# A change to a kernel

A Trainium2 kernel in raw Bass. Each change is traced through the code before it is run; then its result is given, and at the end why.

## The inputs

From the reference program:

~~~python
kernel_name = 'mk_cond_resid_d2_seqx_r2_319e91'
~~~

The reference program's inputs, by name, type and shape:

~~~text
x: float32 [8, 512, 2048]
itok_B_6_15: int32 [8]
itok_B_0_23: int32 [8]
L0_cond_base_weight: float32 [2048, 2048]
L0_cond_base_bias: float32 [2048]
L0_cond_lora_A_w: float32 [32, 16, 2048]
L0_cond_lora_B_w: float32 [32, 2048, 16]
L1_cond_W: float32 [2048, 2048]
L1_cond_b: float32 [2048]
L1_cond_lora_As: float32 [32, 2048, 16]
L1_cond_lora_Bs: float32 [32, 16, 2048]
~~~

## The kernel

This version passes the check below. Parts that the changes do not touch are left out, as marked.

~~~python
import concourse.bass as bass
from concourse import mybir
from contextlib import ExitStack
P = 128
PRODUCTS = (
    ("M5", ((0, 0), (0, 1)), +1, ((1, 1),), 0, (((0, 0), -1), ((0, 1), +1))),
    ("M3", ((0, 0),), 0, ((0, 1), (1, 1)), -1, (((0, 1), +1), ((1, 1), +1))),
    ("M2", ((1, 0), (1, 1)), +1, ((0, 0),), 0, (((1, 0), +1), ((1, 1), -1))),
    ("M4", ((1, 1),), 0, ((1, 0), (0, 0)), -1, (((0, 0), +1), ((1, 0), +1))),
    ("M1", ((0, 0), (1, 1)), +1, ((0, 0), (1, 1)), +1, (((0, 0), +1), ((1, 1), +1))),
    ("M7", ((0, 1), (1, 1)), -1, ((1, 0), (1, 1)), +1, (((0, 0), +1),)),
    ("M6", ((1, 0), (0, 0)), -1, ((0, 0), (0, 1)), +1, (((1, 1), +1),)),
)
NPROD = len(PRODUCTS)
M5, M3, M2, M4, M1, M7, M6 = range(NPROD)
# ... lines 16 to 22 stand in the diff
DOWN = {M5: (1, 0), M3: (1, 1), M2: (0, 0), M4: (0, 1)}
DOWN_ORDER = (M5, M3, M2, M4)
DOWN_AT, A_SPLIT_AT = (1, 3), 8
DOWN_LATE, A_SPLIT_LATE = (5, 7), 12
A_HALF = {0: 1, 1: 0}
def two_layer_lora_kernel(nc, x_t, ids0, ids1, w0_t, w1_t, bias0, bias1,
                          lora_a0, lora_a1, lora_b0, lora_b1, out_t):
    fp32, f32r, i32 = mybir.dt.float32, mybir.dt.float32r, mybir.dt.int32
# ... lines 31 to 33 left out
    BATCH, KT, _, T = x_t.shape
    MT = w0_t.shape[0]
    DIM = KT * P
    SLOTS, RANK, _ = lora_b0.shape
    MH = MT // 2
    KH = KT // 2
    KS = KH // 2
    SW = KS * P
    R2 = 2 * RANK
    QUADS = P // R2
    TT = T // P
    STEPS = MH * 2
    RAW = 4
    RAW2 = 3
    RING = 3
# ... lines 49 to 54 stand in the diff
    NQ = NPL * NPROD
    NG = NQ * STEPS
    GROUPS = KT // 4
    PAIRS = [(2 * mp + mm, h) for mp in range(MH // 2) for h in range(2) for mm in range(2)]
    FOURS = [(4 * mq + mm, h) for mq in range(MH // 4) for h in range(2) for mm in range(4)]
    def order(q):
        return PAIRS if q == 0 else FOURS
    def freed(q, h):
        return max(j for j, (_, hh) in enumerate(order(q)) if hh == h)
    def finished(q, m):
        return order(q).index((m, 1))
# ... lines 66 to 79 left out
    def evict_at(q, m):
        return 1 + (UP_AFTER[q % NPROD][m] if q % NPROD in (M4, M3) else finished(q, m))
# ... lines 82 to 89 left out
    def b_unit(q, m):
        pl, i = divmod(q, NPROD)
        return ((pl - PRE) * len(UPS) + UPS.index(i)) * MH + m
    def b_units_at(g, table):
        out = []
        for q in (g // STEPS, g // STEPS + 1):
            if PRE * NPROD <= q < NQ and q % NPROD in UP:
                out += [(q, m) for m in range(MH) if q * STEPS + table[q % NPROD][m] == g]
        return out
# ... lines 99 to 103 left out
    def x_tiles_at(g, at, first=None):
# ... lines 105 to 112 left out
        per = [KH * (len(pr[3]) == 2) for pr in PRODUCTS]
        return pl * sum(per) + sum(per[:i])
    SUM_TILES = [q * KH + k for q in range(NQ) if len(PRODUCTS[q % NPROD][3]) == 2 for k in range(KH)]
    def is_sum_w(g):
        return len(PRODUCTS[(g // STEPS) % NPROD][1]) == 2
    SUM_STEPS = [0]
    for g in range(NG):
        SUM_STEPS.append(SUM_STEPS[-1] + is_sum_w(g))
    B_AFTER, E_AFTER, Q_AFTER = (0, 1), 3, (5, 6)
    TBANKS = 2
    E_USE, Q_USE = 4, 5
    T_USES = Q_USE + 4
    TURN_AT = ((0, (-1, -1, 0, 0)), (1, (1, 1, 2, 2)), (4, (3, 3, 4, 4)), (2, (5, 5, 6, 6)), (5, (7, 7, 8, 8)),
               (3, (9, 9, 10, 10)), (6, (11, 11, 12, 12)), (7, (13, 14, 15, 15)))
    PARTS = [(pair, mg, at) for pair, ats in TURN_AT for mg, at in zip((0, 2, 1, 3), ats)]
    NPART = len(PARTS)
    PART_OF = {p[:2]: n for n, p in enumerate(PARTS)}
    PARTS_AT = {g: [n for n, p in enumerate(PARTS) if p[2] == g] for g in range(-1, STEPS)}
    PIN, PRAW = 4, 4
    PART_G_AT = [max(at + 2, 1) for _, _, at in PARTS]
    PART_ENDS = {max(n for n, p in enumerate(PARTS) if p[0] == pair): pair for pair, _, _ in PARTS}
    def parts_split(g):
        return [n for n in range(2, NPART) if PART_G_AT[n] == g + 1]
# ... lines 136 to 140 left out
    def x_bank(ns):
        return ns % 2 if ns < KH else ns % XS
    def x_bank_before(ns):
        return ns - 2 if ns < KH else ns - XS
    ctx = ExitStack()
    with ctx:
# ... lines 147 to 152 left out
        def sem(name):
            return ctx.enter_context(nc.semaphore(name))
        v_t = nc.dram_tensor("v_t", (KT, P, DIM), fp32).ap()
        wc_t = nc.dram_tensor("wc_t", (MT, P, DIM), fp32).ap()
        b0t_t = nc.dram_tensor("b0t_t", (P, KT * P), fp32).ap()
        ag_t = nc.dram_tensor("ag_t", (BATCH, P, KT * RANK), fp32).ap()
        pb_t = nc.dram_tensor("pb_t", (3, BATCH, R2, DIM // 2), fp32).ap()
# ... lines 160 to 163 left out
        x_in = sb("x_in", [P, 4, KH, T])
# ... lines 165 to 171 left out
        a_split = sb("a_split", [P, KH, QUADS, R2], f32r)
        a_raw = sb("a_raw", [P, 2, KT, RANK])
        b_raw = sb("b_raw", [P, 2, P])
        b_split = sb("b_split", [P, 2, P], f32r)
        h_split = sb("h_split", [P, 2, T], f32r)
        q_half = sb("q_half", [P, T // 2])
# ... lines 178 to 180 left out
        h_bias = sb("h_bias", [P, BATCH])
        ids = sb("ids", [1, 2, BATCH], i32)
        def over(name, shape, dt, first, byte=0):
            return nc.alloc_sbuf_tensor_at(name, shape, dt, offset=home[first] + byte)
        K1 = 1024
        a_lo = over("a_lo", [P, KH, P], f32r, "a_raw")
        c_acc = over("c_acc", [P, 2, T], fp32, "h_split")
        b_half0 = over("b_half0", [P, KH * P], fp32, "a_raw")
        b_half1 = over("b_half1", [P, KH * P], fp32, "a_split")
        a1_raw = over("a1_raw", [P, BATCH, KT, RANK], fp32, "x_in", 16 * K1)
        b0_rows = over("b0_rows", [P, DIM], fp32, "c_out", 24 * K1)
        b0t_raw = over("b0t_raw", [P, KT, P], fp32, "c_out", 4 * K1)
        b0t_hi = over("b0t_hi", [P, KT, P + 2], f32r, "c_out", 20 * K1 + 256)
        b0t_lo = over("b0t_lo", [P, KT, P + 2], f32r, "c_out", 12 * K1)
        mask = over("mask", [P, P], fp32, "xop_hi", 18 * K1)
        e_bd = over("e_bd", [P, P], fp32, "xop_hi", 18 * K1 + 512)
        e_hi = over("e_hi", [P, P], f32r, "xop_hi", 19 * K1)
        e_lo = over("e_lo", [P, P], f32r, "xop_hi", 19 * K1 + 512)
        e_col = over("e_col", [P, 1], fp32, "q_half")
        b1_rows = over("b1_rows", [P, DIM], fp32, "x_in", 24 * K1)
        b1_hi = over("b1_hi", [P, DIM], f32r, "c_out", 4 * K1)
        b1_lo = over("b1_lo", [P, DIM], f32r, "x_in", 16 * K1)
        q_rows = over("q_rows", [P, DIM], fp32, "c_out", 24 * K1)
        qd_rows = over("qd_rows", [P, DIM // 2], fp32, "c_out", 12 * K1)
        b1d_rows = over("b1d_rows", [P, DIM // 2], fp32, "xop_lo", 16 * K1)
        a1_hi = over("a1_hi", [P, KT, BATCH, RANK], f32r, "x_in", 32 * K1)
        a1_lo = over("a1_lo", [P, KT, BATCH, RANK], f32r, "x_in", 40 * K1)
        w0_part = over("w0_part", [P, PIN, 4, 2 * P], fp32, "x_in")
        v_part = over("v_part", [P, PRAW, 2, SW], fp32, "c_out", 32 * K1)
        vp_hi = over("vp_hi", [P, 2, 2, SW], f32r, "c_out", 48 * K1)
        vp_lo = over("vp_lo", [P, 2, 2, SW], f32r, "c_out", 56 * K1)
        g_row = [over("g_row0", [P, T], fp32, "h_split"), over("g_row1", [P, T], fp32, "w_second", 4 * K1),
                 over("g_row2", [P, T], fp32, "w_second"), over("g_row3", [P, T], fp32, "w_second", 2 * K1)]
# ... lines 214 to 220 stand in the diff
        t_bank = x_sum[0:2]
        part_bank = [acc[2], x_sum[2]]
        part_g = acc[3]
        ident_made = sem("ident_made")
        mask_made = sem("mask_made")
        h_bias_zero = sem("h_bias_zero")
        b0_loaded = sem("b0_loaded")
# ... lines 228 to 235 left out
        b0t_stored = sem("b0t_stored")
        b1_hi_ready = sem("b1_hi_ready")
        b1_lo_ready = sem("b1_lo_ready")
        b1d_ready = sem("b1d_ready")
        e_masked = sem("e_masked")
        e_hi_ready = sem("e_hi_ready")
        e_lo_ready = sem("e_lo_ready")
# ... lines 243 to 250 stand in the diff
        h_bias_loaded = sem("h_bias_loaded")
        part_loaded = [sem(f"part_loaded{i}") for i in range(PIN)]
        part_filled = sem("part_filled")
        part_copied = sem("part_copied")
        part_stored = [sem(f"part_stored{i}") for i in range(PRAW)]
        vp_hi_ready = sem("vp_hi_ready")
        vp_lo_ready = sem("vp_lo_ready")
        gp_done = sem("gp_done")
        gp_copied = sem("gp_copied")
        g_turned = sem("g_turned")
# ... lines 261 to 273 left out
        step_done = sem("step_done")
        up_done = sem("up_done")
        c_updated = sem("c_updated")
        c_diag_done = sem("c_diag_done")
        a_pre_loaded = sem("a_pre_loaded")
        a_pre_summed = sem("a_pre_summed")
        a_loaded = sem("a_loaded")
# ... lines 281 to 287 stand in the diff
        h_hi_ready = sem("h_hi_ready")
        h_lo_ready = sem("h_lo_ready")
        q_loaded = sem("q_loaded")
        p_added = sem("p_added")
        p_stored = sem("p_stored")
        c_zeroed = sem("c_zeroed")
        c_scaled = sem("c_scaled")
# ... lines 295 to 304 left out
            return as_tiles(ap) if pl < PRE else ap
        def x_of(pl, b, k):
            return x_pre[:, b, :, k, :] if pl < PRE else x_in[:, b, k, :]
        def by_columns(pl, b):
            return pl < PRE and (pl, b // 2) != (0, 0)
        def c_of(pl, b, m):
            return c_pre[:, b, :, m, :] if by_columns(pl, b) else shaped(pl, c_out[:, b, m, :])
# ... lines 312 to 317 stand in the diff
            dh, th = PRODUCTS[q % NPROD][3][which]
            pl = q // NPROD
            eng.wait_ge(x_loaded[block_no(dh, th)], (pl + 1) * 16 * KH)
            if pl < PRE and dh == pl:
                eng.wait_ge(u_diag_added, u_diag_count(pl, th))
        def u_diag_count(pl, th):
            return (pl * 2 + (1 - th) + 1) * TT
        def c_diag_count(blk, m):
            return ((0, 1), (0, 0), (1, 0), (1, 1)).index(blk) * TT + m % TT + 1
        U_DIAG_AT = {(0, M5, 10): (0, 1), (0, M3, 1): (0, 0), (0, M6, 3): (1, 1), (1, M2, 2): (1, 0)}
# ... lines 328 to 338 left out
        def f(ap):
            return ap.bitcast(fp32)
# ... lines 341 to 344 left out
        def a_copies(v, which):
            half = a_half(v) if v % 2 else 1 - a_half(v)
            return (a_raw[:, which, half * KH:(half + 1) * KH, :].rearrange("p k (o r) -> p k o r", o=1)
                    .broadcast_to([P, KH, QUADS, RANK]))
# ... lines 349 to 352 left out
        A_SPLIT_IN = {M5: 1, M3: 2, M2: 3, M6: 4}
# ... lines 354 to 362 left out
        def p_add_at(g, late):
            for e, at in enumerate(P_ADD_AT):
                q, j = divmod(g - late - at, STEPS)
                pl, i = divmod(q, NPROD)
                if j == 0 and 0 <= pl < PRE and i in (M3, M4):
                    return pl * 2 + 1 - DOWN[i][0], e
            return None
        C_ADD = [((1, 1), M5, tuple(range(8, 16))), ((0, 1), M3, tuple(range(0, 16, 2))),
                 ((0, 0), M4, tuple(range(8, 16))), ((1, 0), M6, tuple(range(1, 9)))], [
                 ((0, 1), M3, tuple(range(0, 16, 2))), ((1, 1), M4, tuple(range(0, 8))),
                 ((0, 0), M4, tuple(range(8, 16))), ((1, 0), M6, tuple(range(1, 9)))]
        C_TURN_AT = ((M7, 2), (M6, 11))
        def scale_at(g):
            q, j = divmod(g, STEPS)
            pl, i = divmod(q, NPROD)
            for n, (_, at, slots) in enumerate(C_ADD[pl] if pl < PRE else ()):
                if at == i and j in slots:
                    return (pl * 4 + n) * KH + slots.index(j)
# ... lines 381 to 386 left out
        def _(sp):
# ... lines 388 to 394 left out
            def store_part(n):
                pair, mg, _ = PARTS[n]
                sp.wait_ge(part_copied, 2 * n + 2)
                sp.dma_start(v_t[2 * pair:2 * pair + 2, :, mg * SW:(mg + 1) * SW].rearrange("d p n -> p d n"),
                             v_part[:, n % PRAW, :, :]).then_inc(part_stored[n % PRAW], 16)
            def adapter_of(layer, b):
                return sp.value_load(ids[0:1, layer, b:b + 1], min_val=0, max_val=SLOTS - 1)
            def load_w(s):
# ... lines 403 to 407 left out
                if q == M3:
                    n = PART_OF[m // 2, h]
                    sp.wait_ge(part_stored[n % PRAW], (n // PRAW + 1) * 16)
                if s == M2 * STEPS:
                    for i_v in range(PRAW):
                        sp.wait_ge(part_stored[i_v], NPART // PRAW * 16)
# ... lines 414 to 420 left out
            def load_x(pl, half, th, k):
# ... lines 422 to 427 left out
                else:
                    sp.dma_start(x_in[:, b, k, :], x_t[2 * (pl - PRE) + th, half * KH + k, :, :]
# ... lines 430 to 439 left out
            def load_a(u):
                if u == PRE * 2:
                    sp.wait_ge(down_done, PRE * 4)
                    sp.wait_ge(ag_stored, 16)
                else:
                    sp.wait_ge(a_lo_ready, u * 2)
                pl, second = divmod(u, 2)
                b = 2 * (pl - PRE) + 1 - second
                sp.dma_start(a_raw[:, 0, :, :], lora_a0[bass.ds(adapter_of(0, b), 1), :, :]
# ... lines 449 to 458 stand in the diff
                th, rows, _ = UP[i]
                if bu == 0:
                    sp.wait_ge(down_done, PRE * 4)
# ... lines 462 to 472 stand in the diff
                col = (1 - second) * T + h * (T // 2)
                n = u * 4 + e
                if n == 0:
                    sp.wait_ge(h_bias_stored, 16)
                    sp.wait_ge(small_stored, 3 * 16)
                else:
                    sp.wait_ge(p_stored, n * 16)
# ... lines 480 to 483 left out
                sp.dma_start(q_half[:, :], src).then_inc(q_loaded, 16)
            def store_p(u, e):
# ... lines 486 to 491 left out
                else:
                    dst = pb_t[2 if diff else pl, :, 0:RANK, col:col + T // 2]
                sp.dma_start(dst, q_half[:, :]).then_inc(p_stored, 16)
# ... lines 495 to 526 left out
            for b in range(BATCH):
                sp.dma_start(b0_rows[b * RANK:(b + 1) * RANK, :],
                             lora_b0[bass.ds(adapter_of(0, b), 1), :, :].rearrange("o r n -> (o r) n")
# ... lines 530 to 536 left out
            for g in range(NG):
# ... lines 538 to 540 left out
                for n in PARTS_AT.get(g - 1, []) if g > 0 else []:
                    if n + PIN < NPART:
# ... lines 543 to 546 left out
                if g < 2:
                    for b in range(4 * g, 4 * g + 4):
                        sp.dma_start(b1_rows[b * RANK:(b + 1) * RANK, :],
                                     lora_b1[bass.ds(adapter_of(1, b), 1), :, :].rearrange("o r n -> (o r) n")
# ... lines 551 to 563 left out
                if g == 9:
# ... lines 565 to 567 left out
                    sp.dma_start(pb_t[2, :, RANK:R2, :], b1d_rows[:, :]).then_inc(small_stored, 16)
                if q == M1 and j < BATCH:
                    sp.dma_start(pb_t[0:2, j, RANK:R2, :].rearrange("h r n -> r h n"),
                                 lora_b1[bass.ds(adapter_of(1, j), 1), :, :].rearrange("o r (h n) -> (o r) h n", h=2)
                                 ).then_inc(b1_stored, 16)
                if g == 10:
                    sp.wait_ge(h_bias_stored, 16)
                    sp.wait_ge(h_bias_zero, 1)
                    for quad in (0, 2, 3):
                        sp.dma_start(h_bias[quad * R2 + RANK:(quad + 1) * R2, :],
                                     hb_t.rearrange("(b r) -> r b", r=RANK),
                                     allow_slow_non_contiguous=True).then_inc(h_bias_loaded, 16)
                if q == M3 and j < 2:
                    sp.wait_ge(part_filled, 2 * NPART)
                    for k in range(4 * j, 4 * j + 4):
                        load_x(0, 0, 0, k)
                if q == M3 and j == 8:
                    sp.wait_ge(ag_added, GROUPS)
                    sp.dma_start(ag_t.rearrange("b p n -> p b n"), ag[:, :, :, :].rearrange("p b k r -> p b (k r)")
                                 ).then_inc(ag_stored, 16)
                if q == M3 and 8 <= j < 12:
                    for k in range(2 * (j - 8), 2 * (j - 8) + 2):
                        load_x(0, 1, 0, k)
                if pl + 1 < NPL and i in (M7, M6) and j == 2:
                    sp.wait_ge(x_summed, n_sums(q) + KH)
                    if pl < PRE:
                        sp.wait_ge(c_scaled, (pl * 4 + (2 if i == M7 else 3)) * KH)
                if pl + 1 < NPL and i == M7 and j >= 2 and (j % 2 == 0 or j == 15):
                    load_x(pl + 1, 1, 1, (j - 1) // 2)
                if pl + 1 < NPL and i == M6:
                    for n in range(2 * KH):
                        if j == 2 + n * 14 // 16:
                            load_x(pl + 1, 0, 1 - n // KH, n % KH)
                if pl > 0 and i == M3 and j == 0:
                    sp.wait_ge(c_scaled, min(pl, PRE) * 2 * KT)
                if pl > 0 and i == M3 and j % 2 == 0:
                    load_x(pl, 1, 0, j // 2)
                for b in b_units_at(g, B_LOAD_AT):
# ... lines 606 to 626 left out
        def _(pool):
# ... lines 628 to 633 left out
            nc.gpsimd.affine_select(mask[:, :], mask[:, :], [[-RANK, BATCH], [0, RANK]], ALU.is_ge, 0.0,
                                    base=0, channel_multiplier=1).then_inc(mask_made, 1)
            pool.wait_ge(mask_made, 2)
            nc.gpsimd.affine_select(mask[:, :], mask[:, :], [[RANK, BATCH], [0, RANK]], ALU.is_ge, 0.0,
                                    base=RANK - 1, channel_multiplier=-1).then_inc(mask_made, 1)
            for s in range(STEPS):
                (n0, n1), mm = sum_parts(s), s % 2
                pool.wait_ge(part_copied, 2 * n1 + mm + 1)
                if s >= RAW:
                    pool.wait_ge(w_lo_ready, s - RAW + 1)
# ... lines 644 to 649 stand in the diff
                    pool.wait_ge(u_diag_added, u_diag_count(0, th))
                    nc.gpsimd.tensor_tensor(c_of(0, th, m), c_of(0, th, m), x_of(0, th, m),
                                            ALU.add).then_inc(resid_added, 1)
            for s in range(STEPS, NG):
                sign = PRODUCTS[s // STEPS % NPROD][2]
                if is_sum_w(s):
                    r, n = s % RAW, second_no(s)
                    pool.wait_ge(wa_loaded[r], wa_count(s))
                    pool.wait_ge(wb_loaded[n % RAW2], wb_count(s))
                    nc.gpsimd.tensor_tensor(w_raw[:, r, :], w_raw[:, r, :], w_second[:, n % RAW2, :],
                                            ALU.add if sign > 0 else ALU.subtract).then_inc(w_summed, 1)
        @block.scalar
        def _(act_e):
            def copy_part(n, mm):
                act_e.wait_ge(part_filled, 2 * n + mm + 1)
                if n >= PRAW and mm == 0:
                    pair, mg, _ = PARTS[n - PRAW]
                    act_e.wait_ge(part_stored[n % PRAW], n // PRAW * 16)
                    act_e.wait_ge(vp_lo_ready, n - PRAW + 1)
                    if pair < 4:
                        act_e.wait_ge(w_summed, 4 * pair + 2 * (mg % 2) + 2)
                nc.scalar.activation(v_part[:, n % PRAW, mm, :], part_bank[mm][:, :], ACT.Copy).then_inc(part_copied, 1)
            def split_part_hi(n):
                act_e.wait_ge(part_copied, 2 * n + 2)
                if n >= 2:
                    act_e.wait_ge(gp_done, n - 1)
                nc.scalar.activation(flat(vp_hi[:, n % 2, :, :]), flat(v_part[:, n % PRAW, :, :]),
                                     ACT.Copy).then_inc(vp_hi_ready, 1)
            def copy_part_g(n):
                pair = PART_ENDS[n]
                act_e.wait_ge(gp_done, n + 1)
                nc.scalar.activation(g_row[pair // 2][:, pair % 2 * 2 * P:(pair % 2 + 1) * 2 * P], part_g[:, 0:2 * P],
                                     ACT.Copy, scale=2.0).then_inc(gp_copied, 1)
            def w_split_hi(s):
# ... lines 684 to 690 left out
                nc.scalar.activation(flat(w_hi[:, s % RING, :, :]), w_raw[:, r, :], ACT.Copy).then_inc(w_hi_ready, 1)
            def x_split_hi(q, k):
# ... lines 693 to 695 left out
                if len(PRODUCTS[q % NPROD][3]) == 2:
                    ns = n_sums(q) + k
                    act_e.wait_ge(x_summed, ns + 1)
                    src = shaped(q // NPROD, x_sum[x_bank(ns)][:, :])
# ... lines 700 to 702 left out
                nc.scalar.activation(shaped(q // NPROD, xop_hi[:, n % XRING, :]), src, ACT.Copy).then_inc(x_hi_ready, 1)
            def a_split_hi(v):
                act_e.wait_ge(down_done, v)
                if v < PRE * 4:
# ... lines 707 to 710 left out
                    nc.scalar.activation(a_split[:, :, :, :].rearrange("p k c n -> p (k c n)"), b_half0[:, :],
                                         ACT.Copy).then_inc(a_hi_ready, 1)
                    return
                w = v - PRE * 4
                act_e.wait_ge(a_loaded, (w // 2 + 1) * 32)
                if w % 2 == 0:
                    act_e.wait_ge(a_summed, w // 2 + 1)
                for which in range(2):
                    nc.scalar.activation(a_split[:, :, :, which * RANK:(which + 1) * RANK], a_copies(v, which),
# ... lines 720 to 729 stand in the diff
                act_e.wait_ge(down_done, u * 2 + 2)
                if pl > PRE:
                    act_e.wait_ge(up_done, b_unit((pl - 1) * NPROD + (M7 if th == 0 else M6), MH - 1) + 1)
                else:
                    act_e.wait_ge(h_bias_loaded, 48)
                    act_e.wait_ge(c_turned, PRE * 2)
                b = 2 * (pl - PRE) + th
                nc.scalar.activation(h_split[:, th, :], h_acc[:, :], ACT.Identity,
                                     bias=h_bias[:, b:b + 1]).then_inc(h_hi_ready, 1)
            def load_second(s):
# ... lines 740 to 746 left out
                if s == M2 * STEPS:
                    for i_v in range(PRAW):
                        act_e.wait_ge(part_stored[i_v], NPART // PRAW * 16)
# ... lines 750 to 754 left out
                else:
                    act_e.wait_ge(g_turned, GROUPS)
# ... lines 757 to 760 left out
            nc.scalar.activation(h_bias[:, :], ident[:, 0:BATCH], ACT.Copy, scale=0.0).then_inc(h_bias_zero, 1)
            act_e.wait_ge(ids_loaded, 32)
            for b in range(BATCH):
                slot = act_e.value_load(ids[0:1, 1, b:b + 1], min_val=0, max_val=SLOTS - 1)
                act_e.dma_start(a1_raw[:, b, :, :], lora_a1[bass.ds(slot, 1), :, :]
                                .rearrange("o p (k r) -> (o p) k r", r=RANK)).then_inc(a1_loaded, 16)
# ... lines 767 to 772 left out
            act_e.wait_ge(a1_loaded, BATCH * 16)
            nc.scalar.activation(a1_hi[:, :, :, :], a1_raw[:, :, :, :].rearrange("p b k r -> p k b r"),
                                 ACT.Copy).then_inc(a1_hi_ready, 1)
# ... lines 776 to 780 left out
            for g in range(NG):
# ... lines 782 to 796 left out
                if g == 2:
                    act_e.wait_ge(t_copied, 4)
                    act_e.wait_ge(bias_loaded, 32)
                    nc.scalar.activation(b0t_hi[:, :, 0:P], b0t_raw[:, :, :], ACT.Copy).then_inc(b0t_hi_ready, 1)
                    nc.scalar.activation(b0t_hi[:, :, P:], bias[:, 0, :].rearrange("p (k o) -> p k o", o=1)
                                         .broadcast_to([P, KT, 2]), ACT.Copy).then_inc(b0t_hi_ready, 1)
                if g == 3:
                    act_e.wait_ge(a_pre_summed, 1)
                    a_split_hi(0)
                    act_e.wait_ge(b1_loaded, BATCH * 16)
                    act_e.wait_ge(b0t_stored, 16)
                    act_e.wait_ge(b0t_lo_ready, 2)
                    nc.scalar.activation(b1_hi[:, :], b1_rows[:, :], ACT.Copy).then_inc(b1_hi_ready, 1)
# ... lines 810 to 829 stand in the diff
        def _(dve):
            def t_copy(n, dst):
                dve.wait_ge(t_filled, n + 1)
                nc.vector.tensor_copy(dst, t_bank[n % TBANKS][:, :]).then_inc(t_copied, 1)
            def split_part_lo(n):
                dve.wait_ge(vp_hi_ready, n + 1)
                nc.vector.tensor_tensor(flat(vp_lo[:, n % 2, :, :]), flat(v_part[:, n % PRAW, :, :]),
# ... lines 837 to 841 left out
            def x_add(q, k):
                if len(PRODUCTS[q % NPROD][3]) == 2:
# ... lines 844 to 849 left out
                    elif KH <= ns < KH + XS:
                        dve.wait_ge(ag_added, GROUPS)
                    else:
                        dve.wait_ge(x_lo_ready, SUM_TILES[x_bank_before(ns)] + 1)
                    nc.vector.tensor_tensor(shaped(q // NPROD, x_sum[x_bank(ns)][:, :]), x_tile(q, 0, k), x_tile(q, 1, k),
                                            ALU.add if sign > 0 else ALU.subtract).then_inc(x_summed, 1)
            def x_split_lo(q, k):
                n = q * KH + k
                dve.wait_ge(x_hi_ready, n + 1)
                if len(PRODUCTS[q % NPROD][3]) == 2:
                    src = shaped(q // NPROD, x_sum[x_bank(n_sums(q) + k)][:, :])
# ... lines 861 to 865 left out
            def a_add(v):
                if v < PRE * 4:
                    if v % 2 == 0:
                        dve.wait_ge(a_pre_loaded, a_pre_count(v))
                        nc.vector.tensor_tensor(b_half0[:, :], b_half0[:, :], b_half1[:, :], ALU.add
                                                ).then_inc(a_pre_summed, 1)
                    return
                w = v - PRE * 4
# ... lines 874 to 884 stand in the diff
                dve.wait_ge(a_hi_ready, a_hi_count(v))
                if v < PRE * 4:
                    nc.vector.tensor_tensor(flat(a_lo[:, :, :]), b_half0[:, :], f(a_split[:, :, :, :].rearrange("p k c n -> p (k c n)")),
                                            ALU.subtract).then_inc(a_lo_ready, 1)
                    return
                half = a_half(v) if v % 2 else 1 - a_half(v)
                nc.vector.tensor_tensor(a_split[:, :, 1, :].rearrange("p k (t r) -> p t k r", t=2),
                                        a_raw[:, :, half * KH:(half + 1) * KH, :],
                                        f(a_split[:, :, 0, :]).rearrange("p k (t r) -> p t k r", t=2),
                                        ALU.subtract).then_inc(a_lo_ready, 1)
            def b_split_lo(q, m):
# ... lines 896 to 902 stand in the diff
                u = h_unit(pl, th) - PRE * 2
                b = 2 * (pl - PRE) + th
                rows = slice(2 * R2, 3 * R2)
                dve.wait_ge(h_hi_ready, u + 1)
                nc.vector.scalar_tensor_tensor(h_split[rows, th, :], h_acc[rows, :], h_bias[rows, b:b + 1],
                                               f(h_split[rows, th, :]), ALU.add, ALU.subtract
                                               ).then_inc(h_lo_ready, 1)
            def p_add(u, e):
                pl = u // 2
                diff, h = divmod(e, 2)
                part = h_acc[:, h * (T // 2):(h + 1) * (T // 2)]
                dve.wait_ge(down_done, u * 2 + 2)
                dve.wait_ge(q_loaded, (u * 4 + e + 1) * 16)
                if diff and pl == 0:
                    nc.vector.tensor_tensor(q_half[:, :], q_half[:, :], part, ALU.subtract).then_inc(p_added, 1)
                else:
                    nc.vector.tensor_tensor(q_half[:, :], part, q_half[:, :], ALU.add).then_inc(p_added, 1)
            def scale_c(n):
                pl, r = divmod(n, 2 * KT)
                second, first = r // KT, r % KT == 0
# ... lines 923 to 925 left out
                if first:
                    if pl > 0:
                        dve.wait_ge(c_turned, pl * 2)
                    if n == KT:
                        dve.wait_ge(g_turned, 1)
# ... lines 931 to 939 left out
                nc.vector.scalar_tensor_tensor(acc_t, x_of(pl, block_no(half, th), k),
                                               bias[:, 0, tile:tile + 1], acc_t,
                                               ALU.mult, ALU.add).then_inc(c_scaled, 1)
            def c_reduce(n):
# ... lines 944 to 946 left out
                nc.vector.tensor_reduce(c_bias[:, tile:tile + TT], as_tiles(h_acc[:, :]), AXIS.X, ALU.add
                                        ).then_inc(c_reduced, 1)
                dve.wait_ge(c_reduced, n + 1)
                nc.vector.tensor_tensor(c_bias[:, tile:tile + TT], c_bias[:, tile:tile + TT],
                                        bias[:, 1, tile:tile + TT], ALU.add).then_inc(c_biased, 1)
            def add_u_diagonal(pl, th):
                for t in range(TT):
# ... lines 954 to 956 left out
                    nc.vector.tensor_tensor(tile, tile, ident[:, :], ALU.add).then_inc(u_diag_added, 1)
            def evict(q, m):
# ... lines 959 to 970 left out
                if q == M3 and m == 0:
                    dve.wait_ge(gp_done, NPART)
                if q == M2 and m == 0:
                    dve.wait_ge(ag_stored, 16)
                for u, (blk, sign) in enumerate(PRODUCTS[i][5]):
# ... lines 976 to 978 left out
                    turn = TOUCHES[blk].index((i, u, sign))
                    if turn == 0 and pl > 0:
                        dve.wait_ge(out_stored[b], stores(b, pl) * 16)
                    if q == M5:
                        nc.vector.tensor_scalar(c, bank, float(sign), None, ALU.mult).then_inc(c_updated, 1)
# ... lines 984 to 989 left out
                    else:
# ... lines 991 to 993 left out
                        if (q, blk) == (M3, (0, 1)):
# ... lines 995 to 997 left out
                    if pl >= PRE and BIAS_AT[blk] == (i, u):
                        col = oh * MH + m
                        nc.vector.scalar_tensor_tensor(c, bank, c_bias[:, col:col + 1], old,
                                                       ALU.add, ALU.add).then_inc(c_updated, 1)
                    elif sign > 0:
                        nc.vector.tensor_tensor(c, bank, old, ALU.add).then_inc(c_updated, 1)
# ... lines 1004 to 1020 left out
            nc.vector.tensor_tensor(a1_lo[:, :, :, :], a1_raw[:, :, :, :].rearrange("p b k r -> p k b r"),
                                    f(a1_hi[:, :, :, :]), ALU.subtract).then_inc(a1_lo_ready, 1)
            for k in range(KS, KH):
                x_split_lo(0, k)
            for g in range(NG + 4):
# ... lines 1026 to 1037 left out
                if g == 2:
                    dve.wait_ge(t_copied, 4)
                    nc.vector.tensor_tensor(b_half0[:, :], flat(b0t_raw[:, 0:KH, :]), flat(b0t_raw[:, KH:KT, :]),
                                            ALU.add).then_inc(a_pre_summed, 1)
                if g == 3:
                    dve.wait_ge(b0t_hi_ready, 2)
                    dve.wait_ge(bias_loaded, 32)
                    nc.vector.tensor_tensor(b0t_lo[:, :, P:], bias[:, 0, :].rearrange("p (k o) -> p k o", o=1)
                                            .broadcast_to([P, KT, 2]), f(b0t_hi[:, :, P:]),
# ... lines 1047 to 1049 left out
                if g == 4:
# ... lines 1051 to 1057 left out
                    nc.vector.tensor_tensor(e_bd[:, :], bank[:, 0:P], mask[:, :], ALU.mult).then_inc(e_masked, 1)
                    nc.vector.tensor_scalar(e_col[:, :], bank[:, P:P + 1], 2.0, None, ALU.mult).then_inc(t_copied, 1)
# ... lines 1060 to 1062 left out
                                            ).then_inc(e_lo_ready, 1)
                    nc.vector.tensor_tensor(b1d_rows[:, :], b1_rows[:, DIM // 2:], b1_rows[:, 0:DIM // 2],
                                            ALU.subtract).then_inc(b1d_ready, 1)
                if g - 1 in Q_AFTER:
                    for n in range(2):
                        e = 2 * Q_AFTER.index(g - 1) + n
                        t_copy(Q_USE + e, q_rows[:, e * T:(e + 1) * T])
                if g == 8:
# ... lines 1071 to 1081 stand in the diff
                for qq, k in x_tiles_at(g, X_SUM_AT, X_SUM_FIRST):
                    x_add(qq, k)
# ... lines 1084 to 1091 stand in the diff
                if (e := p_add_at(g, 0)) is not None:
                    p_add(*e)
                if (n := scale_at(g)) is not None:
                    scale_c(n)
                if pl < PRE and (i, j) in C_TURN_AT:
                    c_reduce(pl * 2 + C_TURN_AT.index((i, j)))
                for qq, m in evictions(g):
                    if qq != M5 or m < 2:
                        evict(qq, m)
        @block.tensor
        def _(pe):
# ... lines 1103 to 1111 left out
            def make_e():
# ... lines 1113 to 1116 left out
                for kt in range(KT):
                    bh, bl = b0t_hi[:, kt, :], b0t_lo[:, kt, :]
                    nc.tensor.matmul(bank[:, 0:P + 2], cat(a1_hi, kt), bh, start=(kt == 0), stop=False)
                    nc.tensor.matmul(bank[:, 0:P + 2], cat(a1_lo, kt), bh, start=False, stop=False)
                    mm = nc.tensor.matmul(bank[:, 0:P + 2], cat(a1_hi, kt), bl, start=False, stop=(kt == KT - 1))
                mm.then_inc(t_filled, 1)
            def make_q(i):
                n = Q_USE + i
                bank = t_bank[n % TBANKS]
                part = slice(i * T, (i + 1) * T)
# ... lines 1127 to 1129 left out
                nc.tensor.matmul(bank[:, :], e_hi[:, :], b1_hi[:, part], start=True, stop=False)
                nc.tensor.matmul(bank[:, :], e_lo[:, :], b1_hi[:, part], start=False, stop=False)
                nc.tensor.matmul(bank[:, :], e_hi[:, :], b1_lo[:, part], start=False, stop=True).then_inc(t_filled, 1)
# ... lines 1133 to 1142 left out
            def add_part_g(n):
# ... lines 1144 to 1150 left out
                for ml in range(KS):
# ... lines 1152 to 1154 left out
                    nc.tensor.matmul(out, cat(a1_hi, mt), vh, start=(first and ml == 0), stop=False)
                    nc.tensor.matmul(out, cat(a1_lo, mt), vh, start=False, stop=False)
                    mm = nc.tensor.matmul(out, cat(a1_hi, mt), vl, start=False, stop=(n in PART_ENDS and ml == KS - 1))
                mm.then_inc(gp_done, 1)
            def turn_g(n):
                bank = x_sum[n % XS]
                if n == 0:
                    pe.wait_ge(x_lo_ready, 2 * KH)
                    pe.wait_ge(gp_copied, len(PART_ENDS) - 1)
                if n == 2:
                    pe.wait_ge(part_copied, 2 * NPART)
                if n == 3:
                    pe.wait_ge(gp_copied, len(PART_ENDS))
                if n >= XS:
                    pe.wait_ge(ag_added, n - XS + 1)
                for i in range(4):
                    last = nc.tensor.transpose(bank[:, i * P:(i + 1) * P], g_row[n][:, i * P:(i + 1) * P], ident[:, :])
                last.then_inc(g_turned, 1)
# ... lines 1173 to 1200 left out
            def up(q, m):
                pl, i = divmod(q, NPROD)
                bu = b_unit(q, m)
                th = UP[i][0]
                pe.wait_ge(b_lo_ready, bu + 1)
                pe.wait_ge(h_lo_ready, h_unit(pl, th) - PRE * 2 + 1)
                nc.tensor.matmul(bank_of(q, m)[:, :], b_split[:, bu % 2, :],
                                 h_split[:, th, :], start=False, stop=True).then_inc(up_done, 1)
            def turn_c(n):
                pl, second = divmod(n, 2)
                pe.wait_ge(c_scaled, (n + 1) * KT)
# ... lines 1212 to 1222 left out
            for q in range(NQ):
                pl, i = divmod(q, NPROD)
                for j, (m, h) in enumerate(order(q)):
                    s = q * STEPS + j
                    bank = bank_of(q, m)
                    for n in range(NPART):
# ... lines 1229 to 1232 left out
                    if h == 0:
# ... lines 1234 to 1239 left out
                        elif q == 1 and m == 2:
                            pe.wait_ge(part_copied, 2 * NPART)
# ... lines 1242 to 1246 left out
                    first_use = j in (order(q).index((0, 0)), order(q).index((0, 1)))
# ... lines 1248 to 1265 left out
                    mm.then_inc(step_done, 1)
                    if s in B_AFTER:
                        pe.wait_ge(b0_loaded, BATCH * 16)
                        for n in range(2 * s, 2 * s + 2):
                            turn(n, [b0_rows[:, (4 * n + i) * P:(4 * n + i + 1) * P] for i in range(4)])
                    if s == E_AFTER:
                        make_e()
                    if s in Q_AFTER:
                        for n in range(2):
                            make_q(2 * Q_AFTER.index(s) + n)
                    if q == M3 and 2 <= j < 2 + GROUPS:
                        turn_g(j - 2)
                    down_at = DOWN_LATE if is_late(pl, i) else DOWN_AT
                    if i in DOWN and j in down_at:
                        down(q, range(0, KS) if j == down_at[0] else range(KS, KH))
                    if pl < PRE and (i, j + 1) in C_TURN_AT:
                        turn_c(pl * 2 + C_TURN_AT.index((i, j + 1)))
                    if pl >= PRE and i in UP:
                        for m_up in range(MH):
                            if UP_AFTER[i][m_up] == j:
                                up(q, m_up)
def kernel(x, itok_B_6_15, itok_B_0_23, L0_cond_base_weight, L0_cond_base_bias, L0_cond_lora_A_w,
# ... lines 1288 to 1299 left out
    arrays = {
# ... lines 1301 to 1309 left out
        "lora_a1": np.asarray(L1_cond_lora_As).reshape(slots, tiles, P, rank).transpose(0, 2, 1, 3)
# ... lines 1311 to 1323 left out
~~~

## The check

Each version is built for the chip and then run in the instruction-level simulator with its race detector on. The run must end, and the outputs must be finite and agree with the reference within bounds. A version can fail by a data race, a semaphore race, a deadlock, NaN or inf, wrong values, a read of memory that it has not written, or a refusal by the build. The simulator fills memory that was never written with NaN and refuses most reads of bytes that still belong to an earlier tile.

## Change 1, to the kernel above

~~~diff
--- before.py
+++ after.py
@@ -16,7 +16,7 @@
 UP = {M3: (1, 0, +1), M4: (0, 1, +1), M7: (0, 2, -1), M6: (1, 2, +1)}
 UP_AFTER = {M3: (5, 6, 7, 8, 12, 13, 14, 15), M7: (4, 5, 6, 7, 12, 13, 14, 15)}
 B_SPLIT_AT = {M3: (2, 3, 6, 7, 10, 11, 13, 14), M7: (1, 2, 5, 6, 9, 10, 13, 14)}
-B_LOAD_AT = {M3: (-2, -1, 3, 4, 7, 8, 11, 12), M7: (-2, -1, 2, 3, 6, 7, 10, 11)}
+B_LOAD_AT = {M3: (-4, -3, -2, -1, 3, 4, 7, 8), M7: (-4, -3, -2, -1, 2, 3, 6, 7)}
 for late, early in ((M4, M3), (M6, M7)):
     for table in (UP_AFTER, B_SPLIT_AT, B_LOAD_AT):
         table[late] = table[early]
@@ -49,6 +49,7 @@
     XRING = 10
     XS = 3
     BANKS = 4
+    B_PLACES = 4
     assert KT == MT and MH == 8 and KH == 8 and BATCH * RANK == P and R2 == 32 and TT == 4
     PRE = MT * P // (2 * T)
     NPL = PRE + BATCH // 2
@@ -214,7 +215,8 @@
         ag = over("ag", [P, BATCH, KT, RANK], fp32, "c_out", 32 * K1)
         x_pre = over("x_pre", [P, 4, TT, KH, P], fp32, "x_in")
         c_pre = over("c_pre", [P, 4, TT, KH, P], fp32, "c_out")
-        a1_row = over("a1_row", [P, KT, RANK], fp32, "q_half")
+        a1_sum = over("a1_sum", [P, KT, BATCH, RANK], fp32, "x_in", 32 * K1)
+        b_more = over("b_more", [P, 2, P], fp32, "q_half")
         acc = [pb(f"acc{i}") for i in range(BANKS)]
         x_sum = [pb(f"x_sum{i}") for i in range(XS)]
         h_acc = pb("h_acc")
@@ -243,8 +245,7 @@
         qd_ready = sem("qd_ready")
         small_stored = sem("small_stored")
         ag_added = sem("ag_added")
-        a1_row_loaded = sem("a1_row_loaded")
-        a1_row_added = sem("a1_row_added")
+        a1_summed = sem("a1_summed")
         b1_stored = sem("b1_stored")
         ag_stored = sem("ag_stored")
         h_bias_stored = sem("h_bias_stored")
@@ -281,7 +282,7 @@
         a_summed = sem("a_summed")
         a_hi_ready = sem("a_hi_ready")
         a_lo_ready = sem("a_lo_ready")
-        b_loaded = [sem(f"b_loaded{i}") for i in range(2)]
+        b_loaded = [sem(f"b_loaded{i}") for i in range(B_PLACES)]
         b_hi_ready = sem("b_hi_ready")
         b_lo_ready = sem("b_lo_ready")
         down_done = sem("down_done")
@@ -312,6 +313,9 @@
         def x_tile(q, which, k):
             dh, th = PRODUCTS[q % NPROD][3][which]
             return x_of(q // NPROD, block_no(dh, th), k)
+        def b_home(bu):
+            n = bu % B_PLACES
+            return b_raw[:, n, :] if n < 2 else b_more[:, n - 2, :]
         def stores(b, pl):
             return sum(MH // 2 if by_columns(p, b) else MH for p in range(pl))
         def wait_x(eng, q, which):
@@ -449,10 +453,6 @@
                              .rearrange("o p (k r) -> (o p) k r", r=RANK)).then_inc(a_loaded, 16)
                 sp.dma_start(a_raw[:, 1, :, :], ag_t[b, :, :].rearrange("p (k r) -> p k r", r=RANK)
                              ).then_inc(a_loaded, 16)
-                if u == PRE * 2:
-                    sp.wait_ge(p_stored, PRE * 2 * 4 * 16)
-                sp.dma_start(a1_row[:, :, :], lora_a1[bass.ds(adapter_of(1, b), 1), :, :]
-                             .rearrange("o p (k r) -> (o p) k r", r=RANK)).then_inc(a1_row_loaded, 16)
             def load_b(q, m):
                 pl, i = divmod(q, NPROD)
                 bu = b_unit(q, m)
@@ -462,11 +462,11 @@
                     sp.wait_ge(p_stored, PRE * 2 * 4 * 16)
                     sp.wait_ge(small_stored, 3 * 16)
                     sp.wait_ge(b1_stored, BATCH * 16)
-                if bu >= 2:
-                    sp.wait_ge(b_lo_ready, bu - 1)
-                sp.dma_start(b_raw[:, bu % 2, :],
+                if bu >= B_PLACES:
+                    sp.wait_ge(b_lo_ready, bu - B_PLACES + 1)
+                sp.dma_start(b_home(bu),
                              pb_t[rows, 2 * (pl - PRE) + th:2 * (pl - PRE) + th + 1, :, m * P:(m + 1) * P]
-                             .broadcast_to([QUADS, R2, P])).then_inc(b_loaded[bu % 2], 16)
+                             .broadcast_to([QUADS, R2, P])).then_inc(b_loaded[bu % B_PLACES], 16)
             def load_q(u, e):
                 pl, second = divmod(u, 2)
                 diff, h = divmod(e, 2)
@@ -644,6 +644,11 @@
                 nc.gpsimd.tensor_tensor(w_raw[:, s % RAW, :], v_part[:, n0 % PRAW, mm, :],
                                         v_part[:, n1 % PRAW, mm, :], ALU.add).then_inc(w_summed, 1)
             for th in (1, 0):
+                for n in range(GROUPS) if th == 0 else ():
+                    pool.wait_ge(gp_done, NPART)
+                    part = slice(4 * n, 4 * n + 4)
+                    nc.gpsimd.tensor_tensor(a1_sum[:, part, :, :], f(a1_hi[:, part, :, :]), f(a1_lo[:, part, :, :]),
+                                            ALU.add).then_inc(a1_summed, 1)
                 for m in range(KH):
                     pool.wait_ge(c_updated, upd_count(M5, m, th))
                     pool.wait_ge(x_loaded[th], KH * 16)
@@ -720,10 +725,10 @@
                                          ACT.Copy).then_inc(a_hi_ready, 1)
             def b_split_hi(q, m):
                 bu = b_unit(q, m)
-                act_e.wait_ge(b_loaded[bu % 2], (bu // 2 + 1) * 16)
+                act_e.wait_ge(b_loaded[bu % B_PLACES], (bu // B_PLACES + 1) * 16)
                 if bu >= 2:
                     act_e.wait_ge(up_done, bu - 1)
-                nc.scalar.activation(b_split[:, bu % 2, :], b_raw[:, bu % 2, :], ACT.Copy,
+                nc.scalar.activation(b_split[:, bu % 2, :], b_home(bu), ACT.Copy,
                                      scale=float(UP[q % NPROD][2])).then_inc(b_hi_ready, 1)
             def h_split_hi(pl, th):
                 u = h_unit(pl, th)
@@ -810,20 +815,12 @@
                 if g == 4:
                     act_e.wait_ge(e_masked, 1)
                     nc.scalar.activation(e_hi[:, :], e_bd[:, :], ACT.Copy).then_inc(e_hi_ready, 1)
-                if q == M3 and 3 <= j < 3 + GROUPS:
-                    n = j - 3
-                    act_e.wait_ge(g_turned, n + 1)
-                    if n == 0:
-                        for i_v in range(PRAW):
-                            act_e.wait_ge(part_stored[i_v], NPART // PRAW * 16)
-                    nc.scalar.activation(ag[:, :, 4 * n:4 * n + 4, :], x_sum[n % XS][:, :].rearrange(
-                        "p (i b r) -> p b i r", i=4, b=BATCH), ACT.Copy).then_inc(ag_added, 1)
+                for b in b_units_at(g, B_SPLIT_AT):
+                    b_split_hi(*b)
                 for qq, k in x_tiles_at(g, X_HI_AT, X_SPLIT_FIRST):
                     x_split_hi(qq, k)
                 if j == 4 and i in (M4, M3) and pl >= PRE:
                     h_split_hi(pl, DOWN[i][0])
-                for b in b_units_at(g, B_SPLIT_AT):
-                    b_split_hi(*b)
                 if (v := a_unit_at(g)) is not None:
                     a_split_hi(v)
         @block.vector
@@ -874,11 +871,6 @@
                 if w % 2 == 0:
                     other = (1 - a_half(v)) * KH
                     dve.wait_ge(a_loaded, (w // 2 + 1) * 32)
-                    dve.wait_ge(a1_row_loaded, (w // 2 + 1) * 16)
-                    a1w0 = a_raw[:, 1, :, :].rearrange("p k r -> p (k r)")
-                    nc.vector.scalar_tensor_tensor(a1w0, a1_row[:, :, :].rearrange("p k r -> p (k r)"), 2.0, a1w0,
-                                                   ALU.mult, ALU.add).then_inc(a1_row_added, 1)
-                    dve.wait_ge(a1_row_added, w // 2 + 1)
                     nc.vector.tensor_tensor(a_raw[:, :, other:other + KH, :], a_raw[:, :, 0:KH, :], a_raw[:, :, KH:KT, :],
                                             ALU.add).then_inc(a_summed, 1)
             def a_split_lo(v):
@@ -896,7 +888,7 @@
                 bu = b_unit(q, m)
                 rows = slice(3 * R2, P)
                 dve.wait_ge(b_hi_ready, bu + 1)
-                nc.vector.scalar_tensor_tensor(b_split[rows, bu % 2, :], b_raw[rows, bu % 2, :],
+                nc.vector.scalar_tensor_tensor(b_split[rows, bu % 2, :], b_home(bu)[rows, :],
                                                float(UP[q % NPROD][2]), f(b_split[rows, bu % 2, :]),
                                                ALU.mult, ALU.subtract).then_inc(b_lo_ready, 1)
             def h_split_lo(pl, th):
@@ -1071,11 +1063,24 @@
                     dve.wait_ge(t_copied, T_USES)
                     nc.vector.tensor_tensor(qd_rows[:, :], q_rows[:, DIM // 2:], q_rows[:, 0:DIM // 2],
                                             ALU.subtract).then_inc(qd_ready, 1)
+                if q == M3 and 4 <= j < 4 + GROUPS:
+                    n = j - 4
+                    dve.wait_ge(g_turned, n + 1)
+                    dve.wait_ge(a1_summed, n + 1)
+                    if n == 0:
+                        for i_v in range(PRAW):
+                            dve.wait_ge(part_stored[i_v], NPART // PRAW * 16)
+                    nc.vector.scalar_tensor_tensor(
+                        ag[:, :, 4 * n:4 * n + 4, :], a1_sum[:, 4 * n:4 * n + 4, :, :].rearrange("p i b r -> p b i r"), 2.0,
+                        x_sum[n % XS][:, :].rearrange("p (i b r) -> p b i r", i=4, b=BATCH),
+                        ALU.mult, ALU.add).then_inc(ag_added, 1)
                 if j == 4 and i in (M4, M3) and PRE <= pl < NPL:
                     h_split_lo(pl, DOWN[i][0])
                 if (pl, i, j) in U_DIAG_AT:
                     dve.wait_ge(ident_made, 2)
                     add_u_diagonal(*U_DIAG_AT[pl, i, j])
+                for b in b_units_at(g, B_SPLIT_AT):
+                    b_split_lo(*b)
                 for qq, k in x_tiles_at(g, X_LO_AT, X_SPLIT_FIRST):
                     if k >= 2:
                         x_split_lo(qq, k)
@@ -1084,8 +1089,6 @@
                 for qq, k in x_tiles_at(g, X_LO_AT, X_SPLIT_FIRST):
                     if k < 2:
                         x_split_lo(qq, k)
-                for b in b_units_at(g, B_SPLIT_AT):
-                    b_split_lo(*b)
                 if (v := a_unit_at(g)) is not None:
                     a_add(v)
                     a_split_lo(v)
~~~

### Trace

1. The diff in order.
 - B_LOAD_AT: loads four units ahead. B_PLACES = 4.
 - Views: `a1_row` goes; `a1_sum` (x_in + 32 K) and `b_more` (q_half) come.
 - Semaphores: the `a1_row_*` pair goes, `a1_summed` comes; `b_loaded` has four.
 - `b_home(bu)`: places 0, 1 in `b_raw`, 2, 3 in `b_more`.
 - `load_a`: a1_row load and its p_stored wait removed.
 - `load_b`, `b_split_hi`, `b_split_lo`: four places.
 - Pool: four adds into `a1_sum` between the th = 1 and th = 0 residuals.
 - ACT: `ag` copy removed, `b_split_hi` moved earlier.
 - `a_add`: 2·a1 addition removed.
 - DVE: `ag` written at M3 j = 4..7 with 2·a1_sum added; `b_split_lo` moved earlier.

2. Sizes. MH = 8 gives KT = 16, DIM = 2048; R2 = 32 gives RANK 16, BATCH 8; T = 512, PRE = 2. `a1_sum` is 16·8·16·4 = 8192 B at x_in + 32 K, exactly the bytes and layout of `a1_hi`. `b_more` is 2·128·4 = 1024 B, exactly q_half (256·4). Neither overruns its home, and no space is added.

3. Does the in-place add destroy `a1_hi` before its last reader? Readers are `make_e`, `add_part_g` and the DVE subtraction that made `a1_lo`. The pool waits `gp_done` NPART; that increment sits on PE's last part matmul, and PE matmuls complete in program order by the Trainium skill's TensorE page. `make_e` is earlier on PE, and PE consumed `a1_lo` after DVE wrote it. Each add reads and writes one slice elementwise, so the four slices do not touch each other. Closed.

4. Who overwrites x_in 32–48 K next? A block is 8·512·4 = 16 K, so this is block 2, loaded by `load_x(0, 1, 0, k)` at M3 j = 8..11. SP first runs `sp.wait_ge(ag_added, GROUPS)` at j = 8. The fourth `ag_added` is from DVE after `dve.wait_ge(a1_summed, 4)`, so pool reads of `a1_lo` and DVE reads of `a1_sum` precede it. The numbering of `block_no` is left out; the pool's `x_of(0, th, m)` with `x_loaded[th]` fits it.

5. Can the pool's position deadlock DVE? DVE at g = 20 needs `a1_summed` 1. The pool needs first the sixteen sums, then the th = 1 residuals: `u_diag_count(0, 1)` = 4, made at M5 j = 10, and the M5 evictions; finished(0, 7) = 15, so the last is due at g = 16. Then `gp_done` NPART: the last turn is at 15, its PART_G_AT is 17, so it comes around step 17. Nothing there needs DVE beyond g = 19. The th = 0 residuals come after and wait on M3 j = 1 work and on SP loads at j < 2. Closed.

6. PE against DVE. `turn_g(3)` follows step 21 and waits `ag_added` 1, produced at DVE g = 20 from `g_turned` 1, which follows step 18. DVE n = 3 at g = 23 needs `g_turned` 4, after step 21. No cycle. The `x_add` for ns = 8, 9 and 10 waits `ag_added` 4 on DVE's own queue, so it must come after g = 23; those tiles are M4's (q = 3) and use block 2, loaded from M3 j = 8. X_SUM_AT is left out, but that load already places them later.

7. The `ag` write over v_part (c_out + 32 K). The `part_stored` waits moved with it to DVE. ACT's reads of v_part precede `vp_hi_ready`, which DVE waited for. DVE's own reads precede `vp_lo_ready`, then `gp_done`, then `g_turned`. The pool's reads are before `a1_summed` on its queue, and through `w_summed`, ACT's w_hi and DVE's w_lo they are ordered as well. SP stores after `ag_added`; M2's first eviction waits `ag_stored`.

8. Operand legality of the new `scalar_tensor_tensor`. It reads one SBUF and one PSUM tensor, so the PSUM page's limit of one PSUM input holds. Output is fp32 to SBUF. Its inputs have three free dims (b step 16, i step 128, r step 1) that do not merge. Does the form take three? The DVE operands page names three 3-D patterns for `s3s3d3_tt`, which has no immediate; for this form with its 2.0 the Trainium skill does not say. `a1_lo`'s `tensor_tensor` shows three free dims pass there; the printed `scalar_tensor_tensor` calls show at most two. This remains an open risk that no printed line turns into a refusal.

9. Values. Bank columns are (i b r) with tile 4n + i; `a1_sum` is (k b r); both are permuted to (b i r), matching `ag[:, :, 4n:4n+4, :]`. The factor 2.0 equals the removed one. hi + lo restores a1 to near fp32. `a_raw[:, 1]` now arrives complete through `ag_t`, and `a_loaded` 32 still covers both loads.

10. The b ring. Unit 4 of M3 loads at j = 3 and waits `b_lo_ready` of unit 0, split at 2; unit 7 at 8 waits unit 3, split at 7. M6's units 0..3 load at M7 j = 12..15 and wait M7's units 4..7, split at 9, 10, 13, 14. Counts: `b_loaded[bu % 4]` ≥ (bu // 4 + 1)·16, and a place reloads only after its split, so no two loads share a semaphore in flight. DVE's `b_lo_ready` covers ACT's read through `b_hi_ready`.

11. q_half's older users. `load_b` at bu = 0 waits `p_stored` 2·2·4·16 before places 2, 3 are filled. It now stands at q = 15 minus 4 steps. The passing code had the same wait in `load_a(4)`, whose data serves the down of q = 14, so the stores are issued earlier on SP. Closed.

12. The moved splits. ACT at M3 j = 6 waits `up_done` of unit 0, which PE issues after step 5; units 0 and 1 split at 2 and 3, `h_split_hi` at 4. Blocking before the x splits of g = 6 would matter only if step 5 needed them; by the order FOURS the second-half tiles are needed from j = 4, hence split by then. M6's unit 1 at j = 2 waits M7's last up, after M7 step 15. Closed as far as printed lines show.

13. Weighing. The riskiest new access is the in-place `a1_sum` write, closed by `pool.wait_ge(gp_done, NPART)` and by SP's `ag_added` wait. The three-dim `scalar_tensor_tensor` is the remaining doubt, a refusal if the form is narrower. The forecast is a pass.

Verdict before the run: it passes the check (chance of passing: 69 in 100).

### Result

The version was refused by the build.

~~~text
AssertionError: scalar_tensor_tensor: in0 lowers to [[2048, 128], [16, 8], [128, 4], [1, 16]], which has 3 free dimensions of more than one element; the compiler back end takes at most two besides the partition dimension (contiguous dimensions merge: slice or rearrange the operand so that they do, or issue one scalar_tensor_tensor per outer index) (the compiler back end: "ScalarTensorTensor instruction requires 2D or 3D inputs")
  line 1323, in kernel: two_layer_lora_kernel(nc, *args, out)
  line 826, in two_layer_lora_kernel: @block.vector
  line 1073, in _: nc.vector.scalar_tensor_tensor(
~~~

## Trying a fix

Step 8 left this open. The message's in0, `[[2048, 128], [16, 8], [128, 4], [1, 16]]`, is `a1_sum` permuted to (b i r): three free dimensions that do not merge, where `scalar_tensor_tensor` takes at most two. A repair must avoid that form yet keep the factor 2.0 in `ag`.

~~~diff
--- before.py
+++ after.py
@@ -650,4 +650,7 @@
                     nc.gpsimd.tensor_tensor(a1_sum[:, part, :, :], f(a1_hi[:, part, :, :]), f(a1_lo[:, part, :, :]),
                                             ALU.add).then_inc(a1_summed, 1)
+                    pool.wait_ge(a1_summed, 2 * n + 1)
+                    nc.gpsimd.tensor_tensor(a1_sum[:, part, :, :], a1_sum[:, part, :, :], a1_sum[:, part, :, :],
+                                            ALU.add).then_inc(a1_summed, 1)
                 for m in range(KH):
                     pool.wait_ge(c_updated, upd_count(M5, m, th))
@@ -1067,12 +1070,12 @@
                     n = j - 4
                     dve.wait_ge(g_turned, n + 1)
-                    dve.wait_ge(a1_summed, n + 1)
+                    dve.wait_ge(a1_summed, 2 * n + 2)
                     if n == 0:
                         for i_v in range(PRAW):
                             dve.wait_ge(part_stored[i_v], NPART // PRAW * 16)
-                    nc.vector.scalar_tensor_tensor(
-                        ag[:, :, 4 * n:4 * n + 4, :], a1_sum[:, 4 * n:4 * n + 4, :, :].rearrange("p i b r -> p b i r"), 2.0,
-                        x_sum[n % XS][:, :].rearrange("p (i b r) -> p b i r", i=4, b=BATCH),
-                        ALU.mult, ALU.add).then_inc(ag_added, 1)
+                    nc.vector.tensor_tensor(
+                        ag[:, :, 4 * n:4 * n + 4, :].rearrange("p b i r -> p i b r"), a1_sum[:, 4 * n:4 * n + 4, :, :],
+                        x_sum[n % XS][:, :].rearrange("p (i b r) -> p i b r", i=4, b=BATCH),
+                        ALU.add).then_inc(ag_added, 1)
                 if j == 4 and i in (M4, M3) and PRE <= pl < NPL:
                     h_split_lo(pl, DOWN[i][0])
~~~

Both inputs now merge to one free dimension; only the output keeps three, as the output of `a_split_lo`'s `tensor_tensor` does in the passing kernel. The pool doubles `a1_sum` exactly after its own wait, and DVE waits for `2 * n + 2`, so values and `ag_added` counts stay. No space is added. The new count is confined to printed lines; the main risk is a fault elsewhere in the change, in the b ring or moved splits, that the refusal hid. Chance of passing: 77 in 100.

The patched version passed the check.

The run confirms that the build accepts the `tensor_tensor` form and that the values pass; the patched version was not run on a chip. The patch cures the fault for the check. The instruction itself need not be given up: one `scalar_tensor_tensor` per tile i, as the message offers, leaves at most two free dimensions per operand. The patch gives up the fused scaling and puts four more pool adds before the th = 0 residuals.

## Why change 1 failed

The rule that decides the case comes from the compiler back end, as the message quotes it: each operand is judged after its contiguous dimensions have merged. Before the change, `scalar_tensor_tensor` added 2·a1 to operands flattened by `rearrange("p k r -> p (k r)")`, and the permuting write into `ag` was a separate `nc.scalar.activation`, so the limit was never reached there.

On a chip. The build refuses this version, so no program exists and nothing reaches a chip.

The trace in hindsight. Step 8 reached the right place and then let it go. It derived strides "b step 16, i step 128, r step 1", said that they do not merge, and noted that the printed `scalar_tensor_tensor` calls "show at most two". It called this "an open risk that no printed line turns into a refusal", and step 13 still forecast a pass.

Step 8 named the evidence on each side, but the forecast gave it too little weight. The `a1_lo` subtraction that showed three free dimensions passing is a `tensor_tensor`, another instruction, and so is evidence for the form that the patched version uses. The removed code kept the scaling on flat operands and the permutation on ACT. The change joined the two in one instruction whose printed uses gave no support for it.

To carry over. When a change moves a permuting access into `scalar_tensor_tensor`, count the free dimensions of more than one element that each operand keeps after merging; more than two are refused, and a `tensor_tensor` that takes three proves nothing for it.
